# A change to a kernel

A Trainium2 kernel in raw Bass for eight cores. Each change is traced through the code before it is run; then its result is given, and at the end why.

## The inputs

From the reference program:

~~~python
kernel_name = 'mk_seq_preln_d1_jaxref_1024_cff915'
def setup_inputs(seed: int = 0):
    np.random.seed(seed)
    _w = jnp.asarray
    def _L0_attn_setup():
        import jax, jax.numpy as jnp
        import numpy as np
        B_SZ, T, D_MODEL, N_STATE = (4, 4096, 1024, 256)
        D_FF = (int(8 / 3 * D_MODEL) + 7) // 8 * 8
        EPS = 1e-06
        def _rmsnorm(x, w):
            rms = jnp.sqrt(jnp.mean(x * x, axis=-1, keepdims=True) + EPS)
            return x / rms * w
        key = jax.random.key(seed)
        ks = jax.random.split(key, 8)
        return {'x': jax.random.normal(ks[0], (B_SZ, T, D_MODEL), dtype=jnp.float32), 'log_lambda': jax.random.normal(ks[1], (N_STATE,), dtype=jnp.float32) * 0.5 + 3.0, 'B_w': jax.random.normal(ks[2], (N_STATE, D_MODEL), dtype=jnp.float32) / np.sqrt(D_MODEL), 'C_w': jax.random.normal(ks[3], (D_MODEL, N_STATE), dtype=jnp.float32) / np.sqrt(N_STATE), 'D_skip': jnp.zeros((D_MODEL,), dtype=jnp.float32), 'ssm_norm_w': jnp.ones((D_MODEL,), dtype=jnp.float32), 'ffn_norm_w': jnp.ones((D_MODEL,), dtype=jnp.float32), 'w1': jax.random.normal(ks[4], (D_FF, D_MODEL), dtype=jnp.float32) / np.sqrt(D_MODEL), 'w2': jax.random.normal(ks[5], (D_MODEL, D_FF), dtype=jnp.float32) / np.sqrt(D_FF), 'w3': jax.random.normal(ks[6], (D_FF, D_MODEL), dtype=jnp.float32) / np.sqrt(D_MODEL)}
    _L0_attn_in = _L0_attn_setup()
    def _L0_ffn_setup():
        import jax, jax.numpy as jnp
        import numpy as np
        EPS = 1e-05
        def rmsnorm(x):
            return x * jax.lax.rsqrt(jnp.mean(x * x, axis=-1, keepdims=True) + EPS)
        def act_quant(x):
            scale = 127.0 / jnp.clip(jnp.max(jnp.abs(x), axis=-1, keepdims=True), 1e-05)
            q = jnp.clip(jnp.round(x * scale), -128.0, 127.0) / scale
            return x + jax.lax.stop_gradient(q - x)
        def weight_quant(w):
            scale = 1.0 / jnp.clip(jnp.mean(jnp.abs(w)), 1e-05)
            q = jnp.clip(jnp.round(w * scale), -1.0, 1.0) / scale
            return w + jax.lax.stop_gradient(q - w)
        def bitlinear(x, w, b):
            xq = act_quant(rmsnorm(x))
            wq = weight_quant(w)
            return jnp.einsum('bsd,fd->bsf', xq, wq) + b
        key = jax.random.key(seed)
        k0, k1, k2 = jax.random.split(key, 3)
        B, S, D, F = (2, 8192, 1024, 4096)
        x = jax.random.normal(k0, (B, S, D), dtype=jnp.float32)
        w1 = jax.random.normal(k1, (F, D), dtype=jnp.float32) * (1.0 / np.sqrt(D))
        b1 = jnp.zeros((F,), dtype=jnp.float32)
        w2 = jax.random.normal(k2, (D, F), dtype=jnp.float32) * (1.0 / np.sqrt(F))
        b2 = jnp.zeros((D,), dtype=jnp.float32)
        return {'x': x, 'w1': w1, 'b1': b1, 'w2': w2, 'b2': b2}
    _L0_ffn_in = _L0_ffn_setup()
    _d = {
        "L0_attn_x": _L0_attn_in["x"],
        "L0_attn_log_lambda": _L0_attn_in["log_lambda"],
        "L0_attn_B_w": _L0_attn_in["B_w"],
        "L0_attn_C_w": _L0_attn_in["C_w"],
        "L0_attn_D_skip": _L0_attn_in["D_skip"],
        "L0_attn_ssm_norm_w": _L0_attn_in["ssm_norm_w"],
        "L0_attn_ffn_norm_w": _L0_attn_in["ffn_norm_w"],
        "L0_attn_w1": _L0_attn_in["w1"],
        "L0_attn_w2": _L0_attn_in["w2"],
        "L0_attn_w3": _L0_attn_in["w3"],
        "L0_ffn_w1": _L0_ffn_in["w1"],
        "L0_ffn_b1": _L0_ffn_in["b1"],
        "L0_ffn_w2": _L0_ffn_in["w2"],
        "L0_ffn_b2": _L0_ffn_in["b2"],
    }
    _x0 = _d["L0_attn_x"]
    _d["L0_attn_x"] = jax.random.normal(jax.random.fold_in(jax.random.key(seed), 1), (8, 4096, 1024), dtype=_x0.dtype)
    del _x0
    return _d
~~~

## The kernel

This version passes the check below. Parts that the changes do not touch are left out, as marked.

~~~python
import contextlib
import numpy as np
import concourse.bass as bass
import concourse.mybir as mybir
from concourse.bass_utils import run_bass_kernel_spmd
F32 = mybir.dt.float32
BF16 = mybir.dt.bfloat16
FP16 = mybir.dt.float16
FP8 = mybir.dt.float8e4
AF = mybir.ActivationFunctionType
ALU = mybir.AluOpType
AX = mybir.AxisListType
D = 1024
NST = 256
F1 = 2736
F2 = 4096
NC = D // 128
NF = 22
FSL = [(i * 128, min(128, F1 - i * 128)) for i in range(NF)]
GROUPS = [(0, 6), (6, 12), (12, 18), (18, 22)]
EPS_LN = 1e-5
EPS_S = 1e-6
EPS_BL = 1e-5
MAGIC = 12582912.0
HALF = 1536.0
PIECES = [(0, c * 128, j * 512) for c in range(8) for j in range(8)]
PIECES += [(1, c * 128, j * 512) for c in range(32) for j in range(2)]
NPC = len(PIECES)
NTQ = 2
class Waits:
    def __init__(self, e):
        self.e = e
        self.passed = {}
    def wait_ge(self, sem, value):
        if value > self.passed.get(sem.name, 0):
            self.passed[sem.name] = value
            self.e.wait_ge(sem, value)
def build(T=4096):
    TT = 256
    NT = T // TT
    NB = T // 128
    nc = bass.Bass("TRN2", target_bir_lowering=False)
    def dram(name, shape, dt, kind):
        return nc.dram_tensor(name, shape, dt, kind=kind)
# ... lines 45 to 59 left out
    out = dram("out", [T, D], F32, "ExternalOutput").ap()
    xqh = dram("xqh", [T, D], BF16, "Internal").ap()
    xoh = dram("xoh", [T, D], F32, "Internal").ap()
    f1h = dram("f1h", [D, F2], FP8, "Internal").ap()
    f2h = dram("f2h", [F2, D], FP8, "Internal").ap()
    FT = (f1T, f2T)
    FH = (f1h, f2h)
    rearr = lambda ap: ap.rearrange("(c p) t -> p c t", p=128)
    brow = lambda t, n: bass.AP(t, 0, [[0, 128], [1, n]])
    rows = lambda ap, k: ap[k * 128:(k + 1) * 128, :]
    es = contextlib.ExitStack()
    sem = lambda name: es.enter_context(nc.semaphore(name))
    sbA = lambda st, name, shape, dt: st.enter_context(nc.sbuf_tensor(name, shape, dt))
    psA = lambda name, shape: es.enter_context(nc.psum_tensor(name, shape, F32))
    IA = sbA(es, "IA", [128, NB], F32)
    SW = sbA(es, "SW", [128, 2], F32)
    NEGH = sbA(es, "NEGH", [128, 2], F32)
    NEG1 = sbA(es, "NEG1", [128, 1], F32)
    s1 = contextlib.ExitStack()
    w1sb = sbA(s1, "w1sb", [128, NC, F1], BF16)
    w3sb = sbA(s1, "w3sb", [128, NC, F1], BF16)
    ZT = sbA(s1, "ZT", [128, NC, TT], BF16)
    UT = sbA(s1, "UT", [128, NC, TT], BF16)
    bwsb = sbA(s1, "bwsb", [128, NC, NST], BF16)
    cwsb = sbA(s1, "cwsb", [128, 2, D], BF16)
    U = sbA(s1, "U", [128, D], BF16)
    Z = [sbA(s1, "Z%d" % b, [128, D], BF16) for b in range(2)]
    BUS = sbA(s1, "BUS", [128, 2, TT], F32)
    HSB = sbA(s1, "HSB", [128, 2, TT], BF16)
    GS = [sbA(s1, "GS%d" % i, [128, TT], BF16) for i in range(3)]
    GV = sbA(s1, "GV", [128, NF, TT], BF16)
    w2sb = sbA(s1, "w2sb", [128, NF, D], BF16)
    X = sbA(s1, "X", [128, 4, D], F32)
    Tb = [sbA(s1, "T%d" % b, [128, D], F32) for b in range(2)]
    Q = sbA(s1, "Q", [128, D], BF16)
    DP = sbA(s1, "DP", [128, D], F32)
    FNW = sbA(s1, "FNW", [128, D], F32)
    TQ = [sbA(s1, "TQ%d" % i, [128, 512], F32) for i in range(NTQ)]
    TM = sbA(s1, "TM", [128, 512], FP8)
    TO = [sbA(s1, "TO%d" % i, [128, 512], FP8) for i in range(2)]
    SUMS = sbA(s1, "SUMS", [128, NPC], F32)
    SM = sbA(s1, "SM", [128, 112], F32)
    spare = iter(range(0, 112, 2))
    def small(n):
        at = [next(spare) for _ in range((n + 1) // 2)][0]
        return SM[:, at:at + n]
    SUM2 = small(2)
    TH = small(4).rearrange("p (a b) -> p a b", a=2)
    LLS = small(2)
    SNWC = small(NC)
    STATE = small(2)
    STA, STE = [[small(12) for b in range(2)] for _ in range(2)]
    MVA, AR, AA, MVE = [[small(2) for b in range(2)] for _ in range(4)]
    NMA, MS, R3, NME, RE, MXE, GE = [[small(1) for b in range(2)] for _ in range(7)]
    ONES = TQ[0]
    s1.close()
    s2 = contextlib.ExitStack()
    f1q = sbA(s2, "f1q", [128, NC, F2], FP8)
# ... lines 118 to 120 left out
    XQT = [sbA(s2, "XQT%d" % i, [128, NC, 128], BF16) for i in range(3)]
    PRE = [sbA(s2, "PRE%d" % i, [128, 512], F32) for i in range(3)]
    SQJ = sbA(s2, "SQJ", [128, 512], BF16)
    MX8 = sbA(s2, "MX8", [128, 8], F32)
    MS8 = sbA(s2, "MS8", [128, 8], F32)
    SC = [sbA(s2, "SC%d" % i, [128, 1], F32) for i in range(2)]
    MR = sbA(s2, "MR", [128, 2], F32)
    R2 = sbA(s2, "R2", [128, 1], F32)
    G2 = sbA(s2, "G2", [128, 1], F32)
    IV = [sbA(s2, "IV%d" % i, [128, 1], F32) for i in range(2)]
    HQ = sbA(s2, "HQ", [128, F2], BF16)
    H = [sbA(s2, "H%d" % i, [128, F2], FP16) for i in range(2)]
    HQT = [sbA(s2, "HQT%d" % i, [128, F2 // 128, 128], BF16) for i in range(2)]
    XO = [sbA(s2, "XO%d" % i, [128, D], F32) for i in range(3)]
# ... lines 135 to 142 left out
    d_wg = [sem("d_wg%d" % g) for g in range(4)]
    d_w2 = [sem("d_w2%d" % h) for h in range(2)]
    d_x = [sem("d_x%d" % s) for s in range(4)]
    d_ut = sem("d_ut")
    d_zt = sem("d_zt")
    d_xo = [sem("d_xo%d" % s) for s in range(4)]
    d_xq = sem("d_xq")
    d_tq = [sem("d_tq%d" % i) for i in range(NTQ)]
    d_ts = [sem("d_ts%d" % i) for i in range(2)]
    a_set = sem("a_set")
    v_set = sem("v_set")
    g_set = sem("g_set")
    v_as = sem("v_as")
    v_w1, v_w2, v_w3, v_xr, v_z = [sem("v_" + k) for k in ("w1", "w2", "w3", "xr", "z")]
    v_sc = sem("v_sc")
# ... lines 158 to 163 left out
    v_tm = sem("v_tm")
    v_tn = sem("v_tn")
    v_th = sem("v_th")
    a_u, a_hs, a_si, a_sq, a_v, a_abs = [sem("a_" + k) for k in
                                         ("u", "hs", "si", "sq", "v", "abs")]
    p_bu, p_y, p_val, p_o, p_th = [sem("p_" + k) for k in
                                           ("bu", "y", "val", "o", "th")]
    g_a, g_r3, g_e1, g_e2 = [sem("g_" + k) for k in ("a", "r3", "e1", "e2")]
# ... lines 172 to 179 left out
    v_pre, v_hm, v_rd, v_xb, v_hf, v_hq, v_fin = [sem("v_" + k) for k in
                                                  ("pre", "hm", "rd", "xb", "hf", "hq", "fin")]
    a_h, a_hsq = sem("a_h"), sem("a_hsq")
    g_sc, g_c = sem("g_sc"), sem("g_c")
    NG = NF
    slot = lambda t, b: 2 * (t % 2) + b
    P1 = {t: range(32 * (t - 1), 32 * t) for t in range(1, 5)}
    P2 = {t: range(13 * (t - 5), min(13 * (t - 4), NPC)) for t in range(5, 15)}
    def piece(ap, i):
        _, r, c = PIECES[i]
        return ap[r:r + 128, c:c + 512]
    def sync_prog(e):
        q = Waits(e)
        def load_x(t, b):
            s = slot(t, b)
            if t >= 2:
                k = 2 * (t - 2) + b
                q.wait_ge(d_xo[s], 16 * (t // 2))
                q.wait_ge(v_es, 3 * (k + 1))
                q.wait_ge(a_v, k + 1)
            elif t == 1:
                q.wait_ge(a_set, NC)
            e.dma_start(out=X[:, s, :], in_=rows(x, 2 * t + b)).then_inc(d_x[s], 16)
        def store_xo(t, b):
            s = slot(t, b)
            q.wait_ge(v_ev, 2 * t + b + 1)
            e.dma_start(out=rows(xoh, 2 * t + b), in_=X[:, s, :]).then_inc(d_xo[s], 16)
        def store_xq(t, b):
            q.wait_ge(v_q, 2 * t + b + 1)
            e.dma_start(out=rows(xqh, 2 * t + b), in_=Q[:]).then_inc(d_xq, 16)
        def turn_u(t, b):
            q.wait_ge(a_u, 2 * t + b + 1)
            if t:
                q.wait_ge(p_bu, t)
            e.dma_start_transpose(out=UT[:, :, b * 128:(b + 1) * 128], in_=U[:]).then_inc(d_ut, 16)
        def turn_z(t, b):
            q.wait_ge(v_z, 2 * t + b + 1)
            if t:
                q.wait_ge(p_val, NG * t)
            e.dma_start_transpose(out=ZT[:, :, b * 128:(b + 1) * 128],
                                  in_=Z[b][:]).then_inc(d_zt, 16)
        for b in range(2):
            load_x(0, b)
        e.dma_start(out=X[:, 2:4, :], in_=rearr(bwT)).then_inc(d_bw, 16)
        for dst, src in ((SNWC[:], snwc), (LLS[:], ll), (DP[:], brow(dsk, D)),
                         (Tb[0][:], brow(snw, D)), (FNW[:], brow(fnw, D))):
            e.dma_start(out=dst, in_=src).then_inc(d_small, 16)
        for b in range(2):
# ... lines 228 to 230 left out
        for b in range(2):
            turn_z(0, b)
        for t in range(NT):
            for b in range(2):
                if t:
                    store_xo(t - 1, b)
                if t and t + 1 < NT:
                    load_x(t + 1, b)
            for b in range(2):
                if t:
                    store_xq(t - 1, b)
            if t == NT - 1:
                q.wait_ge(p_val, NG * NT)
                q.wait_ge(d_ts[0], 16 * (NPC // 2))
                q.wait_ge(d_ts[1], 16 * (NPC // 2))
                for g in range(8):
                    e.dma_start(out=f1q[:, :, g * 512:(g + 1) * 512],
                                in_=rearr(f1h)[:, :, g * 512:(g + 1) * 512]).then_inc(d_f1[g], 16)
            if t + 1 < NT:
                for b in range(2):
                    turn_u(t + 1, b)
                for b in range(2):
                    turn_z(t + 1, b)
        def turn_xq(i):
            q.wait_ge(d_xq, 16 * (i + 1))
            if i >= 3:
                q.wait_ge(p_m6, 8 * (i - 2))
            e.dma_start_transpose(out=XQT[i % 3][:], in_=rows(xqh, i)).then_inc(d_xqt[i % 3], 16)
        def load_xo(i):
            q.wait_ge(d_xo[i % 4], 16 * (i // 4 + 1))
            if i >= 3:
                q.wait_ge(d_out[i % 3], 16 * (i // 3))
            e.dma_start(out=XO[i % 3][:], in_=rows(xoh, i)).then_inc(d_x2[i % 3], 16)
        def turn_hq(i):
            q.wait_ge(v_hq, i + 1)
            if i >= 2:
                q.wait_ge(p_m7, 2 * (i - 1))
            e.dma_start_transpose(out=HQT[i % 2][:], in_=HQ[:]).then_inc(d_hqt, 16)
        def store_out(i):
            q.wait_ge(v_fin, 2 * (i + 1))
            e.dma_start(out=rows(out, i), in_=XO[i % 3][:]).then_inc(d_out[i % 3], 16)
        for i in range(2):
            turn_xq(i)
        e.dma_start(out=B1T[:], in_=brow(b1d, F2)).then_inc(d_b, 16)
        e.dma_start(out=B2T[:], in_=brow(b2d, D)).then_inc(d_b, 16)
        for b in range(2):
            store_xo(NT - 1, b)
        for g in range(4):
            e.dma_start(out=f2q[:, 8 * g:8 * (g + 1), :],
# ... lines 280 to 285 left out
        for b in range(2):
            store_xq(NT - 1, b)
        turn_hq(0)
        for i in range(NB):
# ... lines 290 to 298 left out
    def pool_prog(e):
        q = Waits(e)
        def group(g):
            f0, f1 = GROUPS[g]
            c0, c1 = f0 * 128, min(f1 * 128, F1)
            for w, wT in ((w1sb, w1T), (w3sb, w3T)):
                e.dma_start(out=w[:, :, c0:c1], in_=rearr(wT)[:, :, c0:c1]).then_inc(d_wg[g], 16)
        def stats_a(t, b):
# ... lines 307 to 319 left out
            q.wait_ge(g_a, 4 * k + 3)
            e.tensor_scalar(out=NMA[b][:], in0=MVA[b][:, 0:1], scalar1=AA[b][:, 0:1],
                            scalar2=-1.0, op0=ALU.mult, op1=ALU.mult).then_inc(g_a, 1)
        def stats_z(t, b):
            k = 2 * t + b
            q.wait_ge(a_sq, k + 1)
            if t:
                q.wait_ge(v_z, k - 1)
                q.wait_ge(g_r3, 2 * (k - 1))
            e.tensor_scalar(out=MS[b][:], in0=MS[b][:], scalar1=1.0, scalar2=EPS_S,
                            op0=ALU.mult, op1=ALU.add).then_inc(g_r3, 1)
            q.wait_ge(g_r3, 2 * k + 1)
            e.tensor_tensor(out=R3[b][:], in0=MS[b][:], in1=NEGH[:, 0:1],
                            op=ALU.pow).then_inc(g_r3, 1)
        def stats_e(t, b):
            k = 2 * t + b
            q.wait_ge(v_es, 3 * (k + 1))
            if t:
                q.wait_ge(a_v, k - 1)
                q.wait_ge(g_e2, 4 * (k - 1))
            e.tensor_scalar(out=NME[b][:], in0=MVE[b][:, 0:1], scalar1=-1.0, scalar2=0.0,
                            op0=ALU.mult, op1=ALU.add).then_inc(g_e1, 1)
            e.tensor_scalar(out=RE[b][:], in0=MVE[b][:, 1:2], scalar1=1.0 + EPS_BL,
                            scalar2=EPS_BL * EPS_LN, op0=ALU.mult, op1=ALU.add).then_inc(g_e1, 1)
            q.wait_ge(g_e1, 3 * k + 2)
            e.tensor_tensor(out=RE[b][:], in0=RE[b][:], in1=NEGH[:, 0:1],
                            op=ALU.pow).then_inc(g_e1, 1)
        def scale_e(t, b):
            k = 2 * t + b
            q.wait_ge(v_mx, k + 1)
            q.wait_ge(g_e1, 3 * (k + 1))
            if t:
                q.wait_ge(v_q1, k - 1)
            e.tensor_scalar(out=MXE[b][:], in0=MXE[b][:], scalar1=RE[b][:], scalar2=1e-5,
                            op0=ALU.mult, op1=ALU.max).then_inc(g_e2, 1)
            q.wait_ge(g_e2, 4 * k + 1)
            e.tensor_scalar(out=IA[:, k:k + 1], in0=MXE[b][:], scalar1=1.0 / 127.0, scalar2=0.0,
                            op0=ALU.mult, op1=ALU.add).then_inc(g_e2, 1)
            q.wait_ge(g_set, 3)
            e.tensor_tensor(out=GE[b][:], in0=MXE[b][:], in1=NEG1[:], op=ALU.pow).then_inc(g_e2, 1)
            q.wait_ge(g_e2, 4 * k + 3)
            e.tensor_scalar(out=GE[b][:], in0=GE[b][:], scalar1=RE[b][:], scalar2=127.0,
                            op0=ALU.mult, op1=ALU.mult).then_inc(g_e2, 1)
        def load_1(i):
            if i >= NTQ:
                q.wait_ge(a_abs, i - NTQ + 1)
            e.dma_start(out=TQ[i % NTQ][:], in_=piece(FT[PIECES[i][0]], i)).then_inc(
                d_tq[i % NTQ], 16)
        def load_2(i):
            if i >= NTQ:
                q.wait_ge(v_tn, i - NTQ + 1)
            else:
                q.wait_ge(p_th, 1)
            n = NPC + i
            e.dma_start(out=TQ[n % NTQ][:], in_=piece(FT[PIECES[i][0]], i)).then_inc(
                d_tq[n % NTQ], 16)
        def store_2(i):
            q.wait_ge(v_tn, i + 1)
            e.dma_start(out=piece(FH[PIECES[i][0]], i), in_=TO[i % 2][:]).then_inc(d_ts[i % 2], 16)
        e.memset(NEGH[:], -0.5).then_inc(g_set, 1)
        e.memset(SUMS[:], 0.0).then_inc(g_set, 1)
        e.memset(NEG1[:], -1.0).then_inc(g_set, 1)
# ... lines 382 to 392 left out
            stats_z(0, b)
        for h in range(2):
            e.dma_start(out=w2sb[:, 11 * h:11 * (h + 1), :],
                        in_=rearr(w2T)[:, 11 * h:11 * (h + 1), :]).then_inc(d_w2[h], 16)
        def pieces(t, n):
            for _ in range(n):
                if t in P1 and nxt[0] < P1[t].stop:
                    load_1(nxt[0])
                    nxt[0] += 1
                elif t in P2 and nxt[1] < P2[t].stop:
                    if nxt[1] >= NTQ:
                        store_2(nxt[1] - NTQ)
                    load_2(nxt[1])
                    nxt[1] += 1
        nxt = [0, 0]
        for t in range(NT):
            last = t + 1 == NT
            for fs in range(NF):
                if t in P1 or fs in (2, 6, 9):
                    pieces(t, 1)
                if t and fs == 0:
                    stats_e(t - 1, 1)
                if t and fs == 1:
                    scale_e(t - 1, 0)
                if t and fs == 5:
                    scale_e(t - 1, 1)
                if not last and fs == 4:
                    stats_a(t + 1, 0)
                if not last and fs == 8:
                    stats_a(t + 1, 1)
                if not last and fs == 19:
                    stats_z(t + 1, 0)
                if not last and fs == 21:
                    stats_z(t + 1, 1)
            pieces(t, 10)
            if t + 1 not in P2 and t in P2:
                for i in range(NPC - NTQ, NPC):
                    store_2(i)
            stats_e(t, 0)
        stats_e(NT - 1, 1)
        for b in range(2):
            scale_e(NT - 1, b)
        def scale_in(i):
            q.wait_ge(g_e2, 4 * (i + 1))
            q.wait_ge(v_th, 5)
            if i >= 2:
                q.wait_ge(v_pre, 8 * (i - 1))
            e.tensor_scalar(out=SC[i % 2][:], in0=IA[:, i:i + 1], scalar1=SW[:, 0:1], scalar2=1.0,
                            op0=ALU.mult, op1=ALU.mult).then_inc(g_sc, 1)
        def chain(i):
            n = 6 * i
            q.wait_ge(v_rd, 2 * (i + 1))
            e.tensor_scalar(out=R2[:], in0=MR[:, 1:2], scalar1=1.0 / F2, scalar2=EPS_BL,
                            op0=ALU.mult, op1=ALU.add).then_inc(g_c, 1)
            q.wait_ge(g_c, n + 1)
            e.tensor_tensor(out=R2[:], in0=R2[:], in1=NEGH[:, 0:1], op=ALU.pow).then_inc(g_c, 1)
            q.wait_ge(g_c, n + 2)
            e.tensor_scalar(out=MR[:, 0:1], in0=MR[:, 0:1], scalar1=R2[:], scalar2=1e-5,
                            op0=ALU.mult, op1=ALU.max).then_inc(g_c, 1)
            q.wait_ge(g_c, n + 3)
            if i:
                q.wait_ge(v_hf, i)
            e.tensor_tensor(out=G2[:], in0=MR[:, 0:1], in1=NEG1[:], op=ALU.pow).then_inc(g_c, 1)
            q.wait_ge(g_c, n + 4)
            e.tensor_scalar(out=G2[:], in0=G2[:], scalar1=R2[:], scalar2=127.0,
                            op0=ALU.mult, op1=ALU.mult).then_inc(g_c, 1)
            if i >= 2:
                q.wait_ge(v_fin, 2 * (i - 1))
            e.tensor_scalar(out=IV[i % 2][:], in0=MR[:, 0:1], scalar1=SW[:, 1:2],
                            scalar2=1.0 / 127.0, op0=ALU.mult, op1=ALU.mult).then_inc(g_c, 1)
        for i in range(2):
            scale_in(i)
        for i in range(NB):
            chain(i)
            if i + 2 < NB:
                scale_in(i + 2)
    def act_prog(e):
        q = Waits(e)
        q.wait_ge(d_small, 80)
        q.wait_ge(d_bw, 16)
        for c in range(NC):
            e.activation(out=bwsb[:, c, :], in_=X[:, 2:4, :].rearrange(
                "p a (c n) -> p (a c) n", c=4)[:, c, :], func=AF.Copy,
                scale=SNWC[:, c:c + 1]).then_inc(a_set, 1)
        e.activation(out=LLS[:], in_=LLS[:], func=AF.Sigmoid).then_inc(a_set, 1)
        def u(t, b):
            k = 2 * t + b
            q.wait_ge(g_a, 4 * (k + 1))
            if k:
                q.wait_ge(d_ut, 16 * k)
            e.activation(out=U[:], in_=X[:, slot(t, b), :], func=AF.Identity, bias=NMA[b][:],
                         scale=AA[b][:, 0:1]).then_inc(a_u, 1)
        def hs(t):
            q.wait_ge(v_sc, 3 * t + 2)
            if t:
                q.wait_ge(p_y, 2 * t)
            e.activation(out=HSB[:], in_=BUS[:], func=AF.Copy).then_inc(a_hs, 1)
        def square(t, b):
            k = 2 * t + b
            q.wait_ge(v_w3, k + 1)
            if t:
                q.wait_ge(d_zt, 32 * t)
                q.wait_ge(g_r3, 2 * (k - 1))
            e.activation(out=Z[b][:], in_=Tb[b][:], func=AF.Square, scale=1.0 / 32.0,
                         accum_out=MS[b][:]).then_inc(a_sq, 1)
        def silu(t, fs):
            n = NF * t + fs
            fsz = FSL[fs][1]
            q.wait_ge(p_val, n + 1)
            if n >= 3:
                q.wait_ge(v_gv, n - 2)
            e.activation(out=GS[n % 3][0:fsz, :], in_=psG[n % 3][0:fsz, 0:TT],
                         func=AF.Silu).then_inc(a_si, 1)
        def centre(t, b):
            k = 2 * t + b
            q.wait_ge(g_e1, 3 * k + 3)
            if t + 1 < NT:
                q.wait_ge(v_z, k + 3)
            e.activation(out=Tb[b][:], in_=X[:, slot(t, b), :], func=AF.Identity,
                         bias=NME[b][:], scale=1.0).then_inc(a_v, 1)
        def abs_pieces(t, n):
            for _ in range(n):
                if t in P1 and nxt[0] < P1[t].stop:
                    i = nxt[0]
                    q.wait_ge(d_tq[i % NTQ], 16 * (i // NTQ + 1))
                    q.wait_ge(g_set, 2)
                    if i:
                        q.wait_ge(a_abs, i)
                    e.activation(out=TQ[i % NTQ][:], in_=TQ[i % NTQ][:], func=AF.Abs,
                                 accum_out=SUMS[:, i:i + 1]).then_inc(a_abs, 1)
                    nxt[0] += 1
        for b in range(2):
            u(0, b)
        hs(0)
        for b in range(2):
            square(0, b)
        nxt = [0]
        for t in range(NT):
            last = t + 1 == NT
            for fs in range(NF):
                silu(t, fs)
                abs_pieces(t, 1)
                if t and fs == 2:
                    centre(t - 1, 1)
                if not last and fs == 8:
                    u(t + 1, 0)
                if not last and fs == 11:
                    u(t + 1, 1)
                if not last and fs == 16:
                    hs(t + 1)
                if not last and fs == 19:
                    square(t + 1, 0)
                if not last and fs == 21:
                    square(t + 1, 1)
            abs_pieces(t, 10)
            centre(t, 0)
        centre(NT - 1, 1)
        for i in range(NB):
            for g in range(8):
                n = 8 * i + g
                q.wait_ge(v_pre, n + 1)
                if i >= 2:
                    q.wait_ge(v_hq, i - 1)
                e.activation(out=H[i % 2][:, g * 512:(g + 1) * 512], in_=PRE[n % 3][:],
                             func=AF.Gelu).then_inc(a_h, 1)
                q.wait_ge(a_h, n + 1)
                if n:
                    q.wait_ge(a_hsq, n)
                if i:
                    q.wait_ge(v_rd, 2 * i)
                e.activation(out=SQJ[:], in_=H[i % 2][:, g * 512:(g + 1) * 512], func=AF.Square,
                             accum_out=MS8[:, g:g + 1]).then_inc(a_hsq, 1)
    def pe_prog(e):
        q = Waits(e)
        def bu(t):
            if t == 0:
                q.wait_ge(a_set, NC)
            else:
                q.wait_ge(v_sc, 3 * t - 1)
            if t == 6:
                q.wait_ge(v_th, 2)
            q.wait_ge(d_ut, 32 * (t + 1))
            for n in range(2):
                for c in range(NC):
                    mm = e.matmul(psBU[:, n * TT:(n + 1) * TT], bwsb[:, c, n * 128:(n + 1) * 128],
                                  UT[:, c, :], start=(c == 0), stop=(c == NC - 1))
            mm.then_inc(p_bu, 1)
        def y(t, b):
            if t == 0:
                q.wait_ge(d_cw, 16)
            q.wait_ge(a_hs, t + 1)
            if t >= 2:
                q.wait_ge(v_ev, 2 * (t - 2) + b + 1)
            for h in range(2):
                for n in range(2):
                    mm = e.matmul(psO[b][:, h * 512:(h + 1) * 512],
                                  HSB[:, n, b * 128:(b + 1) * 128],
                                  cwsb[:, n, h * 512:(h + 1) * 512], start=(n == 0), stop=(n == 1))
            mm.then_inc(p_y, 1)
        def gate_val(t, fs):
            n = NF * t + fs
            off, fsz = FSL[fs]
            if t == 0:
                for g in range(4):
                    if fs == GROUPS[g][0]:
                        q.wait_ge(d_wg[g], 32)
            q.wait_ge(d_zt, 32 * (t + 1))
            if n >= 3:
                q.wait_ge(v_gv, n - 2)
            for k, w in enumerate((w1sb, w3sb)):
                for c in range(NC):
                    mm = e.matmul(psG[n % 3][0:fsz, k * TT:(k + 1) * TT], w[:, c, off:off + fsz],
                                  ZT[:, c, :], start=(c == 0), stop=(c == NC - 1))
            mm.then_inc(p_val, 1)
# ... lines 607 to 625 left out
        for t in range(NT):
# ... lines 627 to 637 left out
            if t == 4:
                q.wait_ge(v_th, 2)
                e.matmul(psBU[:, 0:2], ONES[:, 0:128], SUM2[:], start=True,
                         stop=True).then_inc(p_th, 1)
        def up(i):
            q.wait_ge(d_xqt[i % 3], 16 * (i // 3 + 1))
            for g in range(8):
                n = 8 * i + g
                if i == 0:
                    q.wait_ge(d_f1[g], 16)
                    q.wait_ge(v_gv, NF * NT)
                if n >= 4:
                    q.wait_ge(v_pre, n - 3)
# ... lines 651 to 655 left out
        def dn(i):
            if i < 2:
                q.wait_ge(v_ev, 2 * (NT - 1) + i + 1)
            else:
                q.wait_ge(v_fin, 2 * (i - 1))
# ... lines 661 to 674 left out
    def dve_prog(e):
        q = Waits(e)
        def stats(t, b):
            k = 2 * t + b
            s = slot(t, b)
            q.wait_ge(d_x[s], 16 * (t // 2 + 1))
            if t:
                q.wait_ge(g_a, 4 * (k - 1))
                q.wait_ge(v_w2, k - 1)
                q.wait_ge(v_as, 3 * (k - 1))
            for h in range(2):
                e.bn_stats(out=STA[b][:, 6 * h:6 * h + 6], in_=X[:, s, h * 512:(h + 1) * 512]).then_inc(v_as, 1)
            q.wait_ge(v_as, 3 * k + 2)
            e.bn_aggr(out=MVA[b][:], in_=STA[b]).then_inc(v_as, 1)
        def skip_1(t, b):
            k = 2 * t + b
            q.wait_ge(g_a, 4 * (k + 1))
            q.wait_ge(v_set, 2)
            if t >= 2:
                q.wait_ge(v_q, k - 3)
            if t:
                q.wait_ge(v_z, k - 1)
            e.tensor_scalar(out=Tb[b][:], in0=DP[:], scalar1=AA[b][:, 0:1], scalar2=AA[b][:, 1:2],
                            op0=ALU.mult, op1=ALU.add).then_inc(v_w1, 1)
        def skip_2(t, b):
            k = 2 * t + b
            q.wait_ge(v_w1, k + 1)
            e.scalar_tensor_tensor(out=Tb[b][:], in0=X[:, slot(t, b), :], scalar=MVA[b][:, 0:1],
                                   in1=Tb[b][:], op0=ALU.subtract, op1=ALU.mult).then_inc(v_w2, 1)
        def scan(t):
            for n in range(2):
# ... lines 706 to 718 left out
        def add_y(t, b):
            k = 2 * t + b
            q.wait_ge(p_y, k + 1)
            q.wait_ge(v_w2, k + 1)
            e.tensor_tensor(out=Tb[b][:], in0=Tb[b][:], in1=psO[b][:], op=ALU.add).then_inc(v_w3, 1)
        def skip_x(t, b):
            k = 2 * t + b
            xs = X[:, slot(t, b), :]
            q.wait_ge(v_w3, k + 1)
            e.tensor_tensor(out=xs, in0=xs, in1=Tb[b][:], op=ALU.add).then_inc(v_xr, 1)
        def norm_z(t, b):
            k = 2 * t + b
            q.wait_ge(g_r3, 2 * (k + 1))
            q.wait_ge(d_small, 80)
            e.scalar_tensor_tensor(out=Z[b][:], in0=Tb[b][:], scalar=R3[b][:], in1=FNW[:],
                                   op0=ALU.mult, op1=ALU.mult).then_inc(v_z, 1)
        def gate_val(t, fs):
            n = NF * t + fs
            fsz = FSL[fs][1]
            q.wait_ge(a_si, n + 1)
            q.wait_ge(p_val, n + 1)
            if t:
                q.wait_ge(p_o, 2 * t)
            e.tensor_tensor(out=GV[0:fsz, fs, :], in0=GS[n % 3][0:fsz, :],
                            in1=psG[n % 3][0:fsz, TT:2 * TT], op=ALU.mult).then_inc(v_gv, 1)
        def add_out(t, b):
            k = 2 * t + b
            xs = X[:, slot(t, b), :]
            q.wait_ge(p_o, k + 1)
            q.wait_ge(v_xr, k + 1)
            e.tensor_tensor(out=xs, in0=xs, in1=psO[b][:], op=ALU.add).then_inc(v_ev, 1)
            q.wait_ge(v_ev, k + 1)
            if t:
                q.wait_ge(g_e1, 3 * (k - 1))
                q.wait_ge(v_es, 3 * (k - 1))
            for h in range(2):
                e.bn_stats(out=STE[b][:, 6 * h:6 * h + 6],
                           in_=X[:, slot(t, b), h * 512:(h + 1) * 512]).then_inc(v_es, 1)
            q.wait_ge(v_es, 3 * k + 2)
            e.bn_aggr(out=MVE[b][:], in_=STE[b]).then_inc(v_es, 1)
        def peak(t, b):
            k = 2 * t + b
            q.wait_ge(a_v, k + 1)
            if t:
                q.wait_ge(g_e2, 4 * (k - 1))
            e.tensor_reduce(out=MXE[b][:], in_=Tb[b][:], axis=AX.X, op=ALU.max,
                            apply_absolute_value=True).then_inc(v_mx, 1)
        def quant(t, b):
            k = 2 * t + b
            q.wait_ge(g_e2, 4 * (k + 1))
            e.tensor_scalar(out=Tb[b][:], in0=Tb[b][:], scalar1=GE[b][:], scalar2=MAGIC,
                            op0=ALU.mult, op1=ALU.add).then_inc(v_q1, 1)
            q.wait_ge(v_q1, k + 1)
            if k:
                q.wait_ge(d_xq, 16 * k)
            e.tensor_scalar(out=Q[:], in0=Tb[b][:], scalar1=-MAGIC, scalar2=None,
                            op0=ALU.add).then_inc(v_q, 1)
        def tern(t, n):
            for _ in range(n):
                if t in P2 and nxt[0] < P2[t].stop:
                    i = nxt[0]
                    wi = PIECES[i][0]
                    m = NPC + i
                    w = TQ[m % NTQ]
                    q.wait_ge(v_th, 5)
                    q.wait_ge(d_tq[m % NTQ], 16 * (m // NTQ + 1))
                    if i:
                        q.wait_ge(v_tn, i)
                    e.tensor_scalar(out=TM[:], in0=w[:], scalar1=TH[:, 0, wi:wi + 1], scalar2=None,
                                    op0=ALU.is_gt, saturate=False).then_inc(v_tm, 1)
                    q.wait_ge(v_tm, i + 1)
                    if i >= 2:
                        q.wait_ge(d_ts[i % 2], 16 * (i // 2))
                    e.scalar_tensor_tensor(out=TO[i % 2][:], in0=w[:], scalar=TH[:, 1, wi:wi + 1],
                                           in1=TM[:], op0=ALU.is_lt, op1=ALU.subtract,
                                           reverse1=True, saturate=False).then_inc(v_tn, 1)
                    nxt[0] += 1
        e.memset(STATE[:], 0.0).then_inc(v_set, 1)
        for b in range(2):
            stats(0, b)
        q.wait_ge(d_small, 80)
        e.tensor_tensor(out=DP[:], in0=DP[:], in1=Tb[0][:], op=ALU.mult).then_inc(v_set, 1)
        for b in range(2):
            skip_1(0, b)
# ... lines 803 to 807 left out
        for b in range(2):
            norm_z(0, b)
        nxt = [0]
        for t in range(NT):
            last = t + 1 == NT
            for fs in range(NF):
                gate_val(t, fs)
                if t and fs == 1:
                    peak(t - 1, 0)
                if t and fs == 3:
                    quant(t - 1, 0)
                if t and fs == 5:
                    peak(t - 1, 1)
                if t and fs == 7:
                    quant(t - 1, 1)
                if fs in (2, 6, 9):
                    tern(t, 1)
                if last:
                    continue
                if fs == 4:
                    stats(t + 1, 0)
                if fs == 8:
# ... lines 830 to 838 left out
                if fs == 20:
                    skip_x(t + 1, 0)
            if not last:
                norm_z(t + 1, 0)
                skip_x(t + 1, 1)
                norm_z(t + 1, 1)
            if t == 4:
                q.wait_ge(a_abs, NPC)
                e.tensor_reduce(out=SUM2[:], in_=SUMS[:].rearrange("p (a b) -> p a b", a=2),
                                axis=AX.X, op=ALU.add).then_inc(v_th, 1)
                e.memset(ONES[:, 0:128], 1.0).then_inc(v_th, 1)
            tern(t, 5)
            add_out(t, 0)
            tern(t, 5)
            add_out(t, 1)
            if t == 4:
                q.wait_ge(p_th, 1)
                e.tensor_scalar(out=SW[:], in0=psBU[:, 0:2], scalar1=1.0 / (D * F2), scalar2=1e-5,
                                op0=ALU.mult, op1=ALU.max).then_inc(v_th, 1)
                q.wait_ge(v_th, 3)
                e.tensor_scalar(out=TH[:, 0, :], in0=SW[:], scalar1=0.5, scalar2=None,
                                op0=ALU.mult).then_inc(v_th, 1)
                e.tensor_scalar(out=TH[:, 1, :], in0=SW[:], scalar1=-0.5, scalar2=None,
                                op0=ALU.mult).then_inc(v_th, 1)
        for b in range(2):
            peak(NT - 1, b)
        for b in range(2):
            quant(NT - 1, b)
        def pre(i, g):
            n = 8 * i + g
            q.wait_ge(p_m6, n + 1)
            q.wait_ge(g_sc, i + 1)
            q.wait_ge(d_b, 32)
            if n >= 3:
                q.wait_ge(a_h, n - 2)
            e.scalar_tensor_tensor(out=PRE[n % 3][:], in0=PS6[n % 4][:], scalar=SC[i % 2][:],
                                   in1=B1T[:, g * 512:(g + 1) * 512], op0=ALU.mult,
                                   op1=ALU.add).then_inc(v_pre, 1)
        def hmax(i, g):
            n = 8 * i + g
            q.wait_ge(a_h, n + 1)
            if i:
                q.wait_ge(v_rd, 2 * i)
            e.tensor_reduce(out=MX8[:, g:g + 1], in_=H[i % 2][:, g * 512:(g + 1) * 512], axis=AX.X,
                            op=ALU.max, apply_absolute_value=True).then_inc(v_hm, 1)
        def first(i):
            for g in range(8):
                pre(i, g)
                if g:
                    hmax(i, g - 1)
            hmax(i, 7)
            q.wait_ge(v_hm, 8 * (i + 1))
            q.wait_ge(a_hsq, 8 * (i + 1))
            if i:
                q.wait_ge(g_c, 6 * i)
            e.tensor_reduce(out=MR[:, 0:1], in_=MX8[:], axis=AX.X, op=ALU.max).then_inc(v_rd, 1)
            e.tensor_reduce(out=MR[:, 1:2], in_=MS8[:], axis=AX.X, op=ALU.add).then_inc(v_rd, 1)
        def quant_h(i):
            q.wait_ge(g_c, 6 * i + 5)
            e.tensor_scalar(out=H[i % 2][:], in0=H[i % 2][:], scalar1=G2[:], scalar2=HALF,
                            op0=ALU.mult, op1=ALU.add).then_inc(v_hf, 1)
            q.wait_ge(v_hf, i + 1)
            if i:
                q.wait_ge(d_hqt, 16 * i)
            e.tensor_scalar(out=HQ[:], in0=H[i % 2][:], scalar1=-HALF, scalar2=None,
                            op0=ALU.add).then_inc(v_hq, 1)
        def skip_b(i):
            q.wait_ge(d_x2[i % 3], 16 * (i // 3 + 1))
            e.tensor_tensor(out=XO[i % 3][:], in0=XO[i % 3][:], in1=B2T[:],
                            op=ALU.add).then_inc(v_xb, 1)
        def final(i):
            q.wait_ge(v_xb, i + 1)
            q.wait_ge(g_c, 6 * (i + 1))
            for h in range(2):
                hs = slice(h * 512, (h + 1) * 512)
                q.wait_ge(p_m7, 2 * i + h + 1)
                e.scalar_tensor_tensor(out=XO[i % 3][:, hs], in0=psO[i % 2][:, hs],
                                       scalar=IV[i % 2][:], in1=XO[i % 3][:, hs], op0=ALU.mult,
                                       op1=ALU.add).then_inc(v_fin, 1)
# ... lines 918 to 957 left out
def kernel(**inputs):
    x = np.asarray(inputs["L0_attn_x"], dtype=np.float32)
    B = x.shape[0]
# ... lines 961 to 971 left out
~~~

## The check

Each version is built for the chip and then run in the instruction-level simulator with its race detector on. The run must end, and the outputs must be finite and agree with the reference within bounds. A version can fail by a data race, a semaphore race, a deadlock, NaN or inf, wrong values, a read of memory that it has not written, or a refusal by the build. The simulator fills memory that was never written with NaN and refuses most reads of bytes that still belong to an earlier tile.

## Change 1, to the kernel above

~~~diff
--- before.py
+++ after.py
@@ -26,7 +26,7 @@
 PIECES = [(0, c * 128, j * 512) for c in range(8) for j in range(8)]
 PIECES += [(1, c * 128, j * 512) for c in range(32) for j in range(2)]
 NPC = len(PIECES)
-NTQ = 2
+NTQ = 4
 class Waits:
     def __init__(self, e):
         self.e = e
@@ -82,8 +82,7 @@
     UT = sbA(s1, "UT", [128, NC, TT], BF16)
     bwsb = sbA(s1, "bwsb", [128, NC, NST], BF16)
     cwsb = sbA(s1, "cwsb", [128, 2, D], BF16)
-    U = sbA(s1, "U", [128, D], BF16)
-    Z = [sbA(s1, "Z%d" % b, [128, D], BF16) for b in range(2)]
+    R = [sbA(s1, "R%d" % b, [128, D], BF16) for b in range(2)]
     BUS = sbA(s1, "BUS", [128, 2, TT], F32)
     HSB = sbA(s1, "HSB", [128, 2, TT], BF16)
     GS = [sbA(s1, "GS%d" % i, [128, TT], BF16) for i in range(3)]
@@ -91,7 +90,6 @@
     w2sb = sbA(s1, "w2sb", [128, NF, D], BF16)
     X = sbA(s1, "X", [128, 4, D], F32)
     Tb = [sbA(s1, "T%d" % b, [128, D], F32) for b in range(2)]
-    Q = sbA(s1, "Q", [128, D], BF16)
     DP = sbA(s1, "DP", [128, D], F32)
     FNW = sbA(s1, "FNW", [128, D], F32)
     TQ = [sbA(s1, "TQ%d" % i, [128, 512], F32) for i in range(NTQ)]
@@ -146,8 +144,9 @@
     d_ut = sem("d_ut")
     d_zt = sem("d_zt")
     d_xo = [sem("d_xo%d" % s) for s in range(4)]
-    d_xq = sem("d_xq")
+    d_xq = [sem("d_xq%d" % b) for b in range(2)]
     d_tq = [sem("d_tq%d" % i) for i in range(NTQ)]
+    d_tw = [sem("d_tw%d" % i) for i in range(NTQ)]
     d_ts = [sem("d_ts%d" % i) for i in range(2)]
     a_set = sem("a_set")
     v_set = sem("v_set")
@@ -185,6 +184,8 @@
     slot = lambda t, b: 2 * (t % 2) + b
     P1 = {t: range(32 * (t - 1), 32 * t) for t in range(1, 5)}
     P2 = {t: range(13 * (t - 5), min(13 * (t - 4), NPC)) for t in range(5, 15)}
+    P2_FIRST = min(P2)
+    TERN = (2, 6, 9, 14, 16, 17)
     def piece(ap, i):
         _, r, c = PIECES[i]
         return ap[r:r + 128, c:c + 512]
@@ -206,18 +207,18 @@
             e.dma_start(out=rows(xoh, 2 * t + b), in_=X[:, s, :]).then_inc(d_xo[s], 16)
         def store_xq(t, b):
             q.wait_ge(v_q, 2 * t + b + 1)
-            e.dma_start(out=rows(xqh, 2 * t + b), in_=Q[:]).then_inc(d_xq, 16)
+            e.dma_start(out=rows(xqh, 2 * t + b), in_=R[b][:]).then_inc(d_xq[b], 16)
         def turn_u(t, b):
             q.wait_ge(a_u, 2 * t + b + 1)
             if t:
                 q.wait_ge(p_bu, t)
-            e.dma_start_transpose(out=UT[:, :, b * 128:(b + 1) * 128], in_=U[:]).then_inc(d_ut, 16)
+            e.dma_start_transpose(out=UT[:, :, b * 128:(b + 1) * 128], in_=R[b][:]).then_inc(d_ut, 16)
         def turn_z(t, b):
             q.wait_ge(v_z, 2 * t + b + 1)
             if t:
                 q.wait_ge(p_val, NG * t)
             e.dma_start_transpose(out=ZT[:, :, b * 128:(b + 1) * 128],
-                                  in_=Z[b][:]).then_inc(d_zt, 16)
+                                  in_=R[b][:]).then_inc(d_zt, 16)
         for b in range(2):
             load_x(0, b)
         e.dma_start(out=X[:, 2:4, :], in_=rearr(bwT)).then_inc(d_bw, 16)
@@ -252,7 +253,7 @@
                 for b in range(2):
                     turn_z(t + 1, b)
         def turn_xq(i):
-            q.wait_ge(d_xq, 16 * (i + 1))
+            q.wait_ge(d_xq[i % 2], 16 * (i // 2 + 1))
             if i >= 3:
                 q.wait_ge(p_m6, 8 * (i - 2))
             e.dma_start_transpose(out=XQT[i % 3][:], in_=rows(xqh, i)).then_inc(d_xqt[i % 3], 16)
@@ -360,19 +361,11 @@
             q.wait_ge(g_e2, 4 * k + 3)
             e.tensor_scalar(out=GE[b][:], in0=GE[b][:], scalar1=RE[b][:], scalar2=127.0,
                             op0=ALU.mult, op1=ALU.mult).then_inc(g_e2, 1)
-        def load_1(i):
-            if i >= NTQ:
-                q.wait_ge(a_abs, i - NTQ + 1)
+        def load_2(i):
+            if i < NTQ:
+                q.wait_ge(p_th, 1)
             e.dma_start(out=TQ[i % NTQ][:], in_=piece(FT[PIECES[i][0]], i)).then_inc(
-                d_tq[i % NTQ], 16)
-        def load_2(i):
-            if i >= NTQ:
-                q.wait_ge(v_tn, i - NTQ + 1)
-            else:
-                q.wait_ge(p_th, 1)
-            n = NPC + i
-            e.dma_start(out=TQ[n % NTQ][:], in_=piece(FT[PIECES[i][0]], i)).then_inc(
-                d_tq[n % NTQ], 16)
+                d_tw[i % NTQ], 16)
         def store_2(i):
             q.wait_ge(v_tn, i + 1)
             e.dma_start(out=piece(FH[PIECES[i][0]], i), in_=TO[i % 2][:]).then_inc(d_ts[i % 2], 16)
@@ -396,20 +389,16 @@
                         in_=rearr(w2T)[:, 11 * h:11 * (h + 1), :]).then_inc(d_w2[h], 16)
         def pieces(t, n):
             for _ in range(n):
-                if t in P1 and nxt[0] < P1[t].stop:
-                    load_1(nxt[0])
+                if t in P2 and nxt[0] < P2[t].stop:
+                    i = nxt[0]
+                    store_2(i)
+                    if i + NTQ < NPC:
+                        load_2(i + NTQ)
                     nxt[0] += 1
-                elif t in P2 and nxt[1] < P2[t].stop:
-                    if nxt[1] >= NTQ:
-                        store_2(nxt[1] - NTQ)
-                    load_2(nxt[1])
-                    nxt[1] += 1
-        nxt = [0, 0]
+        nxt = [0]
         for t in range(NT):
             last = t + 1 == NT
             for fs in range(NF):
-                if t in P1 or fs in (2, 6, 9):
-                    pieces(t, 1)
                 if t and fs == 0:
                     stats_e(t - 1, 1)
                 if t and fs == 1:
@@ -424,14 +413,16 @@
                     stats_z(t + 1, 0)
                 if not last and fs == 21:
                     stats_z(t + 1, 1)
-            pieces(t, 10)
-            if t + 1 not in P2 and t in P2:
-                for i in range(NPC - NTQ, NPC):
-                    store_2(i)
+                if fs in TERN:
+                    pieces(t, 1)
+            pieces(t, 3)
             stats_e(t, 0)
+            pieces(t, 4)
+            if t + 1 == P2_FIRST:
+                for i in range(NTQ):
+                    load_2(i)
+        scale_e(NT - 1, 0)
         stats_e(NT - 1, 1)
-        for b in range(2):
-            scale_e(NT - 1, b)
         def scale_in(i):
             q.wait_ge(g_e2, 4 * (i + 1))
             q.wait_ge(v_th, 5)
@@ -462,6 +453,7 @@
                             scalar2=1.0 / 127.0, op0=ALU.mult, op1=ALU.mult).then_inc(g_c, 1)
         for i in range(2):
             scale_in(i)
+        scale_e(NT - 1, 1)
         for i in range(NB):
             chain(i)
             if i + 2 < NB:
@@ -478,9 +470,11 @@
         def u(t, b):
             k = 2 * t + b
             q.wait_ge(g_a, 4 * (k + 1))
-            if k:
-                q.wait_ge(d_ut, 16 * k)
-            e.activation(out=U[:], in_=X[:, slot(t, b), :], func=AF.Identity, bias=NMA[b][:],
+            if t == 1:
+                q.wait_ge(d_zt, 32)
+            elif t > 1:
+                q.wait_ge(d_xq[b], 16 * (t - 1))
+            e.activation(out=R[b][:], in_=X[:, slot(t, b), :], func=AF.Identity, bias=NMA[b][:],
                          scale=AA[b][:, 0:1]).then_inc(a_u, 1)
         def hs(t):
             q.wait_ge(v_sc, 3 * t + 2)
@@ -490,10 +484,10 @@
         def square(t, b):
             k = 2 * t + b
             q.wait_ge(v_w3, k + 1)
-            if t:
-                q.wait_ge(d_zt, 32 * t)
+            q.wait_ge(d_ut, 32 * (t + 1))
+            if t:
                 q.wait_ge(g_r3, 2 * (k - 1))
-            e.activation(out=Z[b][:], in_=Tb[b][:], func=AF.Square, scale=1.0 / 32.0,
+            e.activation(out=R[b][:], in_=Tb[b][:], func=AF.Square, scale=1.0 / 32.0,
                          accum_out=MS[b][:]).then_inc(a_sq, 1)
         def silu(t, fs):
             n = NF * t + fs
@@ -510,16 +504,20 @@
                 q.wait_ge(v_z, k + 3)
             e.activation(out=Tb[b][:], in_=X[:, slot(t, b), :], func=AF.Identity,
                          bias=NME[b][:], scale=1.0).then_inc(a_v, 1)
+        def load_abs(i):
+            e.dma_start(out=TQ[i % NTQ][:], in_=piece(FT[PIECES[i][0]], i)).then_inc(
+                d_tq[i % NTQ], 16)
         def abs_pieces(t, n):
             for _ in range(n):
                 if t in P1 and nxt[0] < P1[t].stop:
                     i = nxt[0]
                     q.wait_ge(d_tq[i % NTQ], 16 * (i // NTQ + 1))
                     q.wait_ge(g_set, 2)
-                    if i:
-                        q.wait_ge(a_abs, i)
                     e.activation(out=TQ[i % NTQ][:], in_=TQ[i % NTQ][:], func=AF.Abs,
                                  accum_out=SUMS[:, i:i + 1]).then_inc(a_abs, 1)
+                    if i and i - 1 + NTQ < NPC:
+                        q.wait_ge(a_abs, i)
+                        load_abs(i - 1 + NTQ)
                     nxt[0] += 1
         for b in range(2):
             u(0, b)
@@ -531,7 +529,8 @@
             last = t + 1 == NT
             for fs in range(NF):
                 silu(t, fs)
-                abs_pieces(t, 1)
+                if fs not in (2, 8, 11, 16, 19, 21):
+                    abs_pieces(t, 1)
                 if t and fs == 2:
                     centre(t - 1, 1)
                 if not last and fs == 8:
@@ -544,7 +543,10 @@
                     square(t + 1, 0)
                 if not last and fs == 21:
                     square(t + 1, 1)
-            abs_pieces(t, 10)
+            if t == 0:
+                for i in range(NTQ):
+                    load_abs(i)
+            abs_pieces(t, 16)
             centre(t, 0)
         centre(NT - 1, 1)
         for i in range(NB):
@@ -730,7 +732,7 @@
             k = 2 * t + b
             q.wait_ge(g_r3, 2 * (k + 1))
             q.wait_ge(d_small, 80)
-            e.scalar_tensor_tensor(out=Z[b][:], in0=Tb[b][:], scalar=R3[b][:], in1=FNW[:],
+            e.scalar_tensor_tensor(out=R[b][:], in0=Tb[b][:], scalar=R3[b][:], in1=FNW[:],
                                    op0=ALU.mult, op1=ALU.mult).then_inc(v_z, 1)
         def gate_val(t, fs):
             n = NF * t + fs
@@ -769,19 +771,20 @@
             e.tensor_scalar(out=Tb[b][:], in0=Tb[b][:], scalar1=GE[b][:], scalar2=MAGIC,
                             op0=ALU.mult, op1=ALU.add).then_inc(v_q1, 1)
             q.wait_ge(v_q1, k + 1)
-            if k:
-                q.wait_ge(d_xq, 16 * k)
-            e.tensor_scalar(out=Q[:], in0=Tb[b][:], scalar1=-MAGIC, scalar2=None,
+            if t + 1 < NT:
+                q.wait_ge(d_zt, 32 * (t + 2))
+            else:
+                q.wait_ge(d_xq[b], 16 * t)
+            e.tensor_scalar(out=R[b][:], in0=Tb[b][:], scalar1=-MAGIC, scalar2=None,
                             op0=ALU.add).then_inc(v_q, 1)
         def tern(t, n):
             for _ in range(n):
                 if t in P2 and nxt[0] < P2[t].stop:
                     i = nxt[0]
                     wi = PIECES[i][0]
-                    m = NPC + i
-                    w = TQ[m % NTQ]
+                    w = TQ[i % NTQ]
                     q.wait_ge(v_th, 5)
-                    q.wait_ge(d_tq[m % NTQ], 16 * (m // NTQ + 1))
+                    q.wait_ge(d_tw[i % NTQ], 16 * (i // NTQ + 1))
                     if i:
                         q.wait_ge(v_tn, i)
                     e.tensor_scalar(out=TM[:], in0=w[:], scalar1=TH[:, 0, wi:wi + 1], scalar2=None,
@@ -820,7 +823,7 @@
                     peak(t - 1, 1)
                 if t and fs == 7:
                     quant(t - 1, 1)
-                if fs in (2, 6, 9):
+                if fs in TERN:
                     tern(t, 1)
                 if last:
                     continue
@@ -847,9 +850,12 @@
                 e.tensor_reduce(out=SUM2[:], in_=SUMS[:].rearrange("p (a b) -> p a b", a=2),
                                 axis=AX.X, op=ALU.add).then_inc(v_th, 1)
                 e.memset(ONES[:, 0:128], 1.0).then_inc(v_th, 1)
-            tern(t, 5)
+            tern(t, 3)
             add_out(t, 0)
-            tern(t, 5)
+            if last:
+                peak(t, 0)
+                quant(t, 0)
+            tern(t, 4)
             add_out(t, 1)
             if t == 4:
                 q.wait_ge(p_th, 1)
@@ -860,10 +866,6 @@
                                 op0=ALU.mult).then_inc(v_th, 1)
                 e.tensor_scalar(out=TH[:, 1, :], in0=SW[:], scalar1=-0.5, scalar2=None,
                                 op0=ALU.mult).then_inc(v_th, 1)
-        for b in range(2):
-            peak(NT - 1, b)
-        for b in range(2):
-            quant(NT - 1, b)
         def pre(i, g):
             n = 8 * i + g
             q.wait_ge(p_m6, n + 1)
@@ -884,6 +886,10 @@
         def first(i):
             for g in range(8):
                 pre(i, g)
+                if i == 0 and g == 2:
+                    peak(NT - 1, 1)
+                if i == 0 and g == 4:
+                    quant(NT - 1, 1)
                 if g:
                     hmax(i, g - 1)
             hmax(i, 7)
~~~

### Trace

1. The hunks, in order.
   - `NTQ` goes from 2 to 4, so `TQ` has four slots of 2048 B.
   - `U`, `Z[0..1]` and `Q` are replaced by `R[0..1]` (2048 B each).
   - `d_xq` is split per b, `d_tw` is added, and `P2_FIRST` and `TERN` are added.
   - Sync: `store_xq`, `turn_u` and `turn_z` read `R[b]`; `turn_xq` waits on `d_xq[i % 2]`.
   - Pool: `load_1` is gone, `load_2` uses `d_tw`, `pieces` stores i and then loads i+4, and `scale_e(NT-1,1)` moves behind the first `scale_in` calls.
   - ACT: `u` and `square` write `R[b]` under new waits; `load_abs` issues the weight loads.
   - DVE: `norm_z` and `quant` write `R[b]`, `tern` is spread differently, and the last `peak`/`quant` move, with b=1 going into `first(0)`.

2. Space in bytes. Removed: 2048 + 4096 + 2048 = 8192. Added: 4096 for `R` and 4096 for `TQ`. The s1 total is unchanged, but addresses move.

3. Weight sums.
   - `load_abs(0..3)` is issued at the end of t=0. Then piece i=1 waits `a_abs` 1 and loads piece 4 into `TQ[0]`; i=64 loads 67 into `TQ[3]` after abs 63; i=124 loads 127.
   - `i - 1 + NTQ < NPC` stops there, so all 128 are loaded once.
   - Each trip takes 16 pieces inside the loop and 16 after, which is 32 per t over t=1..4.
   - Each `d_tq` has one load in flight, and ACT may issue plain DMAs. This part holds.

4. Ternary pass.
   - `TERN` gives 6, then 3 + 4, so 13 per t on both engines; t=14 takes the last 11.
   - Is the first `TQ` overwrite safe against `ONES`? `q.wait_ge(p_th, 1)` follows the matmul that reads `ONES`, and that follows `a_abs` NPC. Safe.
   - Later, `load_2(i+4)` follows `store_2(i)`, which waits `v_tn` i+1, so the slot is free.
   - `d_tw[i % 4]` reaches 16*(i//4+1) from one load at a time.

5. Could Pool and DVE block each other?
   - `tern` i needs the store of piece i-2 and the load issued at piece i-4.
   - At t=5, the `tern` at fs 14 needs the Pool piece of fs 6. Ahead of that stand `stats_a(6,0)` and `scale_e(4,1)`, whose DVE parts come at fs 4 and 5.
   - After the loop, the second and later pieces stand behind `stats_z`, whose squares need `add_y`, which DVE issues earlier.
   - Pool's `load_2(0)` at the end of t=4 needs `p_th`. DVE feeds that with `v_th` 2 before `add_out(4,0)`, and nothing there needs a later Pool instruction. No cycle shows.

6. `R[b]` in steady state. The order is quant(t-1), `store_xq`, u(t+1), `turn_u`, square, `norm_z`, `turn_z`, quant(t).
   - u(1,b) waits `d_zt` 32, which is both `turn_z(0)`.
   - u(2,b) waits `d_xq[b]` 16, which is store 0; u(15,b) waits 224, which is stores 0..13.
   - square(t,b) waits `d_ut` 32(t+1); `norm_z` follows it through `a_sq` and `g_r3`.
   - quant(0) waits `d_zt` 64 and quant(14) waits 512. quant(15,b) waits `d_xq[b]` 240, which is stores 0..14.
   - `turn_xq(31)` waits `d_xq[1]` 256.
   - `u(t+1,0)` at ACT fs 8 needs `quant(t-1,0)`, at DVE fs 3. This chain is sound within phase 1.

7. Phase 2 reuses the same bytes: `s1.close()` is followed by the s2 tensors. Offsets from the common base, new s1: `w1sb` and `w3sb` end at 87552; `ZT`, `UT`, `bwsb` and `cwsb` (4096 each) end at 103936. So `R[0]` is 103936..105984 and `R[1]` is 105984..108032. Before the change, `Q` lay at 195584..197632 (behind `X`, then `T0`, `T1`).

8. s2: `f1q` ends at 32768. Lines 118 to 120 are left out. The names used and not defined elsewhere are `f2q`, `B1T` and `B2T`; with fp8 and two F32 tensors they end at 86016, which is an inference. Then `XQT` ends at 92160, `PRE` at 98304, `SQJ` at 99328 and the small ones near 99424. `HQ` is about 99424..107616 and `H[0]` about 107616..115808; the last `XO` ends near 152672. Old `Q` was beyond all of s2. New `R[0]` lies under `HQ`, and `R[1]` lies under `HQ` and the first bytes of `H[0]`. If the bias tensors were narrower, `R` would lie under `H[0]` and `H[1]` instead; it is inside s2 either way.

9. Is the last reading of `R` ordered before phase 2 writes there?
   - `store_xq(15,0)` reads `R[0]` and raises `d_xq[0]` to 256. The printed waiters of `d_xq` are `u`, `quant` and `turn_xq`; only `turn_xq(30)` and `turn_xq(31)` await 256.
   - `quant_h(0)` writes all of `HQ` after `q.wait_ge(g_c, 5)`, its own `v_hf`, and, because of `if i:`, no DMA wait.
   - `chain(0)` on Pool follows `v_rd`, which does not depend on the store.
   - Sync issues `store_xq(15,b)` late, before `turn_hq(0)`, but that restrains only sync. The DMA read of `R` and the DVE write of `HQ` are therefore unordered.
   - The Trainium skill's DMA page makes the full semaphore count the proof of completion; no DVE wait takes it before this write.

10. An earlier pair under the same layout: ACT writes `H[0][:, 0:512]`, about 107616..108640, after `v_pre` 1. `store_xq(14,1)` reads `R[1]` up to 108032. The wait that covers it, `d_xq[1]` 240, stands in quant(15,1), which DVE issues only after pre(0,4). `pre(0,0)` needs `p_m6`, `g_sc` and `d_b`, none of which follows that store's completion. Sync's later DMAs do not prove it either, since completion is not FIFO. This pair is unordered too.

11. The moved `quant(NT-1,1)` also writes `R[1]` after pre(0,4). `hmax(0,0)` has by then seen `a_h` 1, so the write follows `H(0,0)` and leaves bf16 integers in the first fp16 columns of `H[0]`. `quant_h(0)` then reads those. So values would be wrong as well, and its in-place write to `H[0]` meets the pending `store_xq(15,1)`.

12. Weighing. The pieces, the loads and the phase 1 order of `R` close. Moving the quantised rows from `Q`, outside phase 2's reach, into `R`, underneath `HQ` and `H`, leaves DMA reads unordered with ACT and DVE writes. These occur during the run, before outputs are compared, so the race should be reported ahead of the wrong values of step 11. The exact overlap rests on left-out sizes, but every plausible size puts `R` under a phase 2 buffer. The forecast is a data race.

Verdict before the run: it fails with a data race (chance of passing: 6 in 100).

### Result

The version failed with a data race.

~~~text
RaceCondition: Single-core race (core 0)
WRITE(H0) without proper synchronization with prior op READ(R1) that updates d_xq1 to 256, but this WRITE only waited on d_xq1 >= 240. The prior op is SDMA packets on HWDGE queue of SP (qSPDynamicHW) engines 0,1,2,3,4,5,6,7,8,9,10,11,12,13,14,15 (#184 on engine 0).
Prior Instruction I-22549 :  SP DMACopy out=[dt.bfloat16@xqh_set+4063232:[[1024, 128], [1, 1024]]] in=[dt.bfloat16@R1_set:[[1024, 128], [1, 1024]]] queue=qSPDynamicHW mode=Copy oob_is_err=True cce_op=AluOpType.bypass single_packet=False ant_dge_precooked=True  update:S[d_xq1]+=16
Current Instruction I-15462 : DVE TensorScalarPtr out=[dt.float16@H0_set:[[4096, 128], [1, 4096]]] in=[dt.float16@H0_set:[[4096, 128], [1, 4096]], dt.float32@G2_set:[[1, 128], [1, 1]], 1536] op0=AluOpType.mult reverse0=False op1=AluOpType.add reverse1=False apply_transpose=False is_tensor_scalar_addr=False is_scalar_tensor_tensor=False is_tensor_tensor_scan=False negate_second_output=False  update:S[v_hf]++1
  Fil
~~~

## Trying a fix

Steps 8 and 11 found this: `quant_h(0)` writes `H0` in place while `store_xq(15,1)` (offset 4063232, row 3968) reads `R1`. DVE's 240 covers stores 0..14, not 256. Restoring a place behind `Tb`, outside phase 2, separates every such pair without new waits; the message ends at "Fil".

~~~diff
--- before.py
+++ after.py
@@ -83,5 +83,4 @@
     bwsb = sbA(s1, "bwsb", [128, NC, NST], BF16)
     cwsb = sbA(s1, "cwsb", [128, 2, D], BF16)
-    R = [sbA(s1, "R%d" % b, [128, D], BF16) for b in range(2)]
     BUS = sbA(s1, "BUS", [128, 2, TT], F32)
     HSB = sbA(s1, "HSB", [128, 2, TT], BF16)
@@ -91,4 +90,5 @@
     X = sbA(s1, "X", [128, 4, D], F32)
     Tb = [sbA(s1, "T%d" % b, [128, D], F32) for b in range(2)]
+    R = [sbA(s1, "R%d" % b, [128, D], BF16) for b in range(2)]
     DP = sbA(s1, "DP", [128, D], F32)
     FNW = sbA(s1, "FNW", [128, D], F32)
~~~

`R` moves to 189440..193536, beyond the likely s2 end of 152672, and the s1 total is unchanged. `BUS` through `Tb` move down 4096 bytes. `X` starts at 164864, still clear, while the buffers now under `HQ` and `H` have their last readers ahead of `add_out(15,1)`. The left-out sizes and a second fault in the moved `peak` and `quant` remain the risks; both look small. Chance of passing: 87 in 100.

The patched version passed the check.

The run confirms that the new layout builds and that the race is gone; the patched version was not run on a chip. The patch cures the fault and gives up neither an overlap nor a part of the change. That `s2` ends near 152672 rests on left-out lines 118 to 120. A place directly behind `w2sb` looks possible too. A DVE wait for the last `store_xq` alone would leave the overwriting of step 11.

## Why change 1 failed

The rule is that bytes which a later stack reuses may be written only in an order behind the old tenant's last DMA read: here, for a DMA of sync and a write by DVE, by a wait, direct or through other engines, for that DMA's full count, as the Trainium skill's DMA page has it, or for a later count that proves the read done; a wait that covers the store before it proves nothing about the last one.

The kernel before the change also let DVE go on without the last store, but its `Q` stood behind `X` and `Tb`, likely beyond `s2`'s end.

A chip can be harmed too: the store may carry overwritten bytes into `xqh`. A chip run was not made.

The trace in hindsight. The forecast was right. Step 9 decided it, with the unawaited last `store_xq`. It chose the pair `R[0]`/`HQ`; the message names `R1`/`H0`, the pair step 11 mentions at its end, so the cause is the same.

Step 10 is false, and with it the ACT part of step 12. `store_xq(14,1)` runs on all 16 engines, and so does the later `f1q` load on the same queue. Per the Trainium skill's DMA page, an engine's semaphore increment lands only after that engine's earlier writes, so `d_f1[0]` at 16, which `up(0)` awaits before `p_m6`, does prove that store complete. The run agrees: ACT's writes to `H[0]` come before `quant_h(0)`, and that pair was not reported. No awaited DMA follows `store_xq(15,1)` before `quant_h(0)`, so step 9 is untouched. Step 5 understates one point: on Pool the first piece after the loop stands behind `stats_z` too.

Step 8 rested on left-out lines 118 to 120. The result settles that `R1` overlaps `H0`; the `HQ` pair and step 11's wrong values were not run to a report. The patched version has none of these if, as step 8 infers, `s2` ends below the moved `R`; its pass agrees with that.

To carry over. When a buffer moves within a stack whose bytes a later stack reuses, compute the new offsets, and check that each write to the new tenant is ordered, directly or through other engines, after the old tenant's last accesses, and after its last DMA read rather than only the one before it.
